# A change to a kernel

A Trainium2 kernel in raw Bass. Each change is traced through the code before it is run; then its result is given, and at the end why.

## The inputs

The reference program's inputs, by name, type and shape:

~~~text
x: float32 [6250, 128]
src: int32 [106250]
dst: int32 [106250]
edge_weight: float32 [106250]
L0_gnn_W1: float32 [257, 128]
L0_gnn_b1: float32 [128]
L0_gnn_W2: float32 [128, 128]
L0_gnn_b2: float32 [128]
L0_gnn_U1: float32 [256, 128]
L0_gnn_c1: float32 [128]
L0_gnn_U2: float32 [128, 128]
L0_gnn_c2: float32 [128]
L1_gnn_factors: float32 [6250, 128]
L1_gnn_Wm: float32 [256, 128]
L1_gnn_bm: float32 [128]
L1_gnn_Wc: float32 [256, 128]
L1_gnn_bc: float32 [128]
L2_gnn_W: float32 [4, 128, 32]
L2_gnn_a_l: float32 [4, 32]
L2_gnn_a_r: float32 [4, 32]
L3_gnn_W_in: float32 [2, 128, 128]
L3_gnn_W_out: float32 [2, 128, 128]
~~~

## The kernel

This version passes the check below. Parts that the changes do not touch are left out, as marked.

~~~python
from contextlib import ExitStack
import concourse.bass as bass
from concourse import mybir
P = 128
E = 106250
N = 6250
F = 128
HEADS = 4
HID = F // HEADS
EB = 512
CT = EB // P
NB = -(-E // EB)
NB += -NB % CT
EP = NB * EB
T = EP // P
TC = -(-T // P)
TL = T - (TC - 1) * P
NG = -(-N // EB)
NT = NG * CT
NP = NT * P
NR = -(-N // P)
CLEARED = (0, 16, 32)
GROUP_TILES = [min(CT, NR - g * CT) for g in range(NG)]
# ... lines 24 to 30 stand in the diff
ACT = mybir.ActivationFunctionType
F32 = mybir.dt.float32
BF16 = mybir.dt.bfloat16
I32 = mybir.dt.int32
# ... lines 35 to 58 left out
def gnn_program(nc, a, out):
    ctx = ExitStack()
    def sb(name, shape, dt=F32):
        return ctx.enter_context(nc.sbuf_tensor(name, shape, dt))
# ... lines 63 to 68 left out
    with ctx:
# ... lines 70 to 72 left out
        dst_d = dram("dst_rows", [T, P])
        last_dst_d = dram("tile_last_dst", [1, T])
        last_first_d = dram("tile_last_first", [1, T], BF16)
# ... lines 76 to 80 left out
        send_d = dram("sender_table", [NR * P, F])
# ... lines 82 to 85 left out
        scan_d = dram("scan_rows", [EP, F])
        att_scan_d = dram("attention_scan_rows", [EP, F + HEADS])
        ident = sb("ident", [P, P])
        x_nm = sb("x_nm", [P, NT, F])
        xT = sb("xT", [P, NP])
        src_cols = sb("src_cols", [P, T], I32)
        rank_cols = sb("rank_cols", [P, T])
        need_i = [sb(f"need_i{j}", [1, NG], I32) for j in range(3)]
# ... lines 94 to 99 stand in the diff
        w1 = sb("w1", [P, 2, F]); w1w = sb("w1w", [1, F]); b1 = sb("b1", [P, 1])
        w2 = sb("w2", [P, F]); b2 = sb("b2", [P, F])
        u1 = sb("u1", [P, 2, F]); c1 = sb("c1", [P, 1]); u2 = sb("u2", [P, F]); c2 = sb("c2", [P, F])
        wm = sb("wm", [P, 2, F]); bm = sb("bm", [P, 1]); wc = sb("wc", [P, 2, F]); bc = sb("bc", [P, 1])
# ... lines 104 to 106 left out
        gath_all = sb("gath", [P, 2 * STRETCH, CT, F + HEADS])
        gath = [gath_all[:, s, :, :] for s in range(2 * STRETCH)]
        gath_flat = gath_all[:, :, :, :].rearrange("p s c f -> p (s c f)")
        joint = [gath_flat[:, s * CT * 2 * F:(s + 1) * CT * 2 * F].rearrange("p (c f) -> p c f", f=2 * F) for s in range(RING)]
        factor = [gath_flat[:, s * CT * F:(s + 1) * CT * F].rearrange("p (c f) -> p c f", f=F) for s in range(SLOTS)]
# ... lines 112 to 121 left out
        RT = STRETCH * CT
        NS = NB // STRETCH
        over_head = sb("over_head", [P, RT * P])
        spare = [over_head[:, r * CT * F:(r + 1) * CT * F].rearrange("p (c f) -> p c f", f=F) for r in range(RT // CT)]
        tile_of = sb("tile_of", [P, RT]); head_of = sb("head_of", [P, HEADS]); head_ofT = sb("head_ofT", [HEADS, P])
        bar_c = sb("bar_c", [P, NS, P], BF16); first_c = sb("first_c", [P, NS, P], BF16); last_bar = sb("last_bar", [HEADS, T], BF16)
# ... lines 128 to 140 left out
        bank = [ps(f"bank{k}") for k in range(8)]
        agg, aggT, y_nm, prod = recv[0:2], scan, recv[2:4], [sb(f"prod{s}", [P, EB]) for s in range(2)]
        xT_new, recv_o = den, same
        firsts = x_new
        v_done = sem("v_done")
        a_done = sem("a_done")
        node_got = [sem(f"node_got{g}") for g in range(NG)]
# ... lines 148 to 178 left out
        gathered = [sem(f"gathered{s}") for s in range(RING)]
        e_gath_free = sem("e_gath_free")
        factor_out = [sem(f"factor_out{s}") for s in range(RING)]
        recv_in = [sem(f"recv_in{s}") for s in range(SLOTS)]
# ... lines 183 to 189 left out
        e_scan = sem("e_scan"); e_scan_free = sem("e_scan_free")
        e_back = sem("e_back"); e_back_free = sem("e_back_free")
        e_rows = sem("e_rows")
        stored = [sem(f"stored{s}") for s in range(SLOTS)]
        t_cb_free = sem("t_cb_free"); t_gath_free = sem("t_gath_free")
        rank_in = [sem(f"rank_in{h}") for h in range(2)]; e_rank_free = sem("e_rank_free")
# ... lines 196 to 200 left out
        with ExitStack() as pctx:
# ... lines 202 to 204 left out
            def carve(where, shape, dt=F32):
                n = shape[0] * (shape[1] if len(shape) > 1 else 1)
                words = n // {BF16: 2, U8: 4}.get(dt, 1)
# ... lines 208 to 228 left out
            end_f = psb("end_f", [P, NT])
# ... lines 230 to 250 left out
            full = (TC - 1) * P
            rest = E // P - full
            left = E % P
            with nc.Block() as block:
                @block.sync
                def _(sp):
                    sp.wait_ge(filled, 3)
                    sp.sem_inc(filled, -3)
                    for r, t in ((dst_r, a["dst"]), (src_r, a["src"])):
                        sp.dma_start(r[:, 0:TC - 1, :], t[0:full * P].rearrange("(c p k) -> p c k", p=P, k=P)).then_inc(loaded, 16)
# ... lines 261 to 334 left out
                def _(act):
# ... lines 336 to 355 left out
                    def keep_turned(q, s):
                        act.wait_ge(fac_turned, 1)
                        act.sem_inc(fac_turned, -1)
                        act.activation(hid[s % 2][:, :], bank[5 + s % 2][:, :], ACT.Copy).then_inc(facT, 1)
                    def store(q, s):
# ... lines 361 to 365 left out
                        act.activation(rows[s % 2][:, :, 0:F], bank[7][:, :].rearrange("p (t f) -> p t f", f=F), ACT.Copy).then_inc(a_done, 1)
# ... lines 367 to 379 left out
                def _(pool):
                    pool.memset(dst_r[:, TC - 1, :], N).then_inc(filled, 1)
                    pool.memset(src_r[:, TC - 1, :], 0).then_inc(filled, 1)
                    pool.memset(prev_r[:, 1:TC], N).then_inc(p_done, 1)
                    pool.memset(prev_r[:, 0:1], -1).then_inc(p_done, 1)
                    pool.memset(ident[:, :], 0.0).then_inc(p_done, 1)
                    pool.memset(eps[:, :], LN_EPS).then_inc(p_done, 1)
                    pool.memset(over_head[:, :], 0.0).then_inc(p_done, 1)
                    pool.memset(tail[:, :], float(EP)).then_inc(p_done, 1)
                    pool.iota(node_i[:, :], pattern=[[P, NT]], base=0, channel_multiplier=1).then_inc(p_done, 1)
# ... lines 390 to 392 left out
                    pool.affine_select(out=ident[:, :], in_=ident[:, :], compare_op=ALU.not_equal, fill=1.0, base=0,
                                       pattern=[[-1, P]], channel_multiplier=1).then_inc(ident_done, 1)
                    pool.affine_select(out=over_head[:, :], in_=over_head[:, :], compare_op=ALU.not_equal, fill=1.0, base=0,
                                       pattern=[[-1, RT * HEADS], [0, HID]], channel_multiplier=1).then_inc(ident_done, 1)
                    for g in range(4):
                        pool.wait_ge(tiles_ready, 1)
                        pool.sem_inc(tiles_ready, -1)
                        for t in range(quarter[g], quarter[g + 1]):
                            pool.indirect_dma_start(out=found[:, t, :], out_offset=None, in_=dst_d[:, :],
                                                    in_offset=bass.IndirectOffsetOnAxis(ap=tiles_i[:, t:t + 1], axis=0)).then_inc(found_in[g], 16)
                @block.vector
                def _(v):
                    def chain(ins):
                        ins.then_inc(v_done, 1)
                        v.wait_ge(v_done, 1)
                        v.sem_inc(v_done, -1)
# ... lines 409 to 430 left out
                    v.tensor_tensor(goes[:, :, 1:P], dst_f[:, :, 1:P], dst_f[:, :, 0:P - 1], ALU.is_equal).then_inc(v_done, 1)
                    v.tensor_tensor(goes[:, :, 0], dst_f[:, :, 0], prev_f[:, :], ALU.is_equal).then_inc(v_done, 1)
# ... lines 433 to 437 left out
                    for c in range(TC):
                        v.tensor_tensor_scan(rank_f[:, c, :], begins[:, c, :], begins[:, c, :], 0.0, ALU.add, ALU.max).then_inc(v_done, 1)
# ... lines 440 to 448 left out
                    for c in range(TC):
# ... lines 450 to 453 left out
                        v.tensor_copy(rank_cols[:, c * P:c * P + n], bank[c % 2][:, P:P + n]).then_inc(turn_free, 1)
# ... lines 455 to 470 left out
                    def count_tiles(lo, hi):
                        v.sem_inc(v_done, 1)
                        with v.Fori(lo // 2, hi // 2) as q:
                            for u in range(2):
                                v.wait_ge(v_done, 1)
                                v.sem_inc(v_done, -1)
                                v.tensor_scalar(junk[u][:, :], lasts[:, :], node_f[:, bass.ds(q * 2 + u, 1)], None, ALU.is_lt, ALU.add,
                                                accum_out=tiles[:, bass.ds(q * 2 + u, 1)]).then_inc(v_done, 1)
# ... lines 479 to 483 left out
                    def count_inside(lo, hi, g):
                        v.wait_ge(found_in[g], 16 * (hi - lo))
                        v.sem_inc(v_done, 1)
                        with v.Fori(lo // 2, hi // 2) as q:
                            for u in range(2):
                                v.wait_ge(v_done, 1)
                                v.sem_inc(v_done, -1)
                                v.tensor_scalar(junk[u][:, 0:P], found[:, bass.ds(q * 2 + u, 1), :], node_f[:, bass.ds(q * 2 + u, 1)], None, ALU.is_lt, ALU.add,
                                                accum_out=inside[:, bass.ds(q * 2 + u, 1)]).then_inc(v_done, 1)
# ... lines 493 to 499 left out
                    chain(v.scalar_tensor_tensor(start_f[:, :], tiles[:, :], float(P), inside[:, :], ALU.mult, ALU.add))
                    v.sem_inc(start_ready, 1)
                    chain(v.tensor_scalar(need_f[:, 0:NG - 1], start_f[0:1, CT:NT:CT], 1.0, float(EB - 1), ALU.max, ALU.add))
                    chain(v.tensor_copy(need_i[0][:, 0:NG - 1], need_f[:, 0:NG - 1]))
                    chain(v.tensor_scalar(need_i[0][:, 0:NG - 1], need_i[0][:, 0:NG - 1], EB.bit_length() - 1, None, ALU.logical_shift_right))
                    for j in (1, 2):
                        chain(v.tensor_scalar(need_i[j][:, 0:NG - 1], need_i[0][:, 0:NG - 1], NB - CLEARED[j], None, ALU.max))
                    v.wait_ge(turned, 1)
                    v.sem_inc(turned, -1)
                    chain(v.tensor_copy(start_t[:, :], bank[2][0:NT, 0:P]))
# ... lines 510 to 512 left out
                    chain(v.tensor_copy(end_f[:, :], bank[3][:, 0:NT]))
                    chain(v.tensor_tensor(lone[:, :], end_f[:, :], start_f[:, :], ALU.subtract))
                    chain(v.tensor_scalar(mask[:, :], lone[:, :], 1.0, None, ALU.min))
                    chain(v.tensor_scalar(inv_deg[:, :], lone[:, :], 1.0, None, ALU.max))
                    chain(v.reciprocal(inv_deg[:, :], inv_deg[:, :]))
# ... lines 518 to 523 stand in the diff
                    chain(v.tensor_tensor(lone[:, :], lone[:, :], node_f[:, :], ALU.add))
                    chain(v.tensor_copy(start_i[:, :], lone[:, :]))
                    for at in (start_i, end_i):
                        v.tensor_scalar(node_i[:, :], at[:, :], P - 1, 2, ALU.bitwise_and, ALU.logical_shift_left).then_inc(v_done, 1)
                        v.tensor_scalar(tiles_i[:, :], at[:, :], 7, CT - 1, ALU.logical_shift_right, ALU.bitwise_and).then_inc(v_done, 1)
# ... lines 529 to 534 left out
                def _(pe):
# ... lines 536 to 538 left out
                    for c in range(TC):
# ... lines 540 to 542 left out
                        pe.transpose(bank[c % 2][:, 0:P], src_f[:, c, :], ident[:, :])
                        pe.transpose(bank[c % 2][:, P:2 * P], rank_f[:, c, :], ident[:, :]).then_inc(turned, 1)
                    pe.wait_ge(heads_ready, 1)
                    pe.sem_inc(heads_ready, -1)
                    pe.transpose(bank[4][0:HEADS, 0:P], head_of[:, :], ident[:, :]).then_inc(turned, 1)
# ... lines 548 to 556 left out
                    def product(q, s):
# ... lines 558 to 561 left out
                        for c in range(CT):
                            ins = pe.matmul(bank[7][:, c * P:(c + 1) * P], hid[s % 2][:, c * P:(c + 1) * P], wm[:, 1, :], start=True, stop=True)
# ... lines 564 to 567 left out
                    pe.transpose(bank[2][0:NT, 0:P], start_f[:, :], ident[:, :]).then_inc(turned, 1)
                    pe.wait_ge(end_in, 16)
                    pe.sem_inc(end_in, -16)
                    pe.transpose(bank[3][:, 0:NT], end_t[:, :], ident[0:NT, 0:NT]).then_inc(turned, 1)
                    pe.wait_ge(turn_free, 2)
                    pe.sem_inc(turn_free, -2)
        t_gathered = [sem(f"t_gathered{s}") for s in range(2 * STRETCH)]
# ... lines 575 to 585 left out
        t_carryT = sem("t_carryT")
        t_dlastT = sem("t_dlastT")
        t_dcarryT = sem("t_dcarryT")
        t_sumT = sem("t_sumT")
# ... lines 590 to 596 stand in the diff
            norm = k in (1, 2, 3, 5)
            turn = k in (0, 1, 2, 3)
            makes_recv = k in (0, 1, 2)
            by_matmul = k in (0, 1, 2)
            wx, wa = {1: (u1[:, 0, :], u1[:, 1, :]), 2: (wc[:, 0, :], wc[:, 1, :]), 4: (w_in[:, 0, :], w_in[:, 1, :]),
                      5: (w_out[:, 0, :], w_out[:, 1, :])}.get(k, (None, None))
            back = u2 if k == 1 else ident
# ... lines 604 to 606 left out
            from_d = att_scan_d if k == 3 else scan_d
            to_d = {0: joint_d[:, 0:F], 2: att_d, 3: send_d, 4: send_d}.get(k)
            to_w = F + HEADS if k == 2 else F
            agg_ps, hid_ps, rows_ps, x_ps, tab_ps = bank[0:2], bank[2], bank[4:6], bank[6], bank[7]
# ... lines 611 to 613 left out
            ring = spare if k == 1 else [gath[j] for j in range(NG)] if k == 3 else gath[RING:2 * STRETCH] if k >= 4 else gath[SLOTS:2 * STRETCH]
            checked = (3, 7, 11) if k == 2 else (3, 7) if k == 3 else (3,)
            need = need_i[{1: 1, 3: 2}.get(k, 0)]
            got_before, scattered_before = started["node"], started["scatter"]
            tiles_of = [sum(GROUP_TILES[s::2]) for s in range(2)]
            def tiles(q, s):
                lo = (2 * q + s) * CT
                return slice(lo, lo + GROUP_TILES[2 * q + s])
            def nodes(q, s):
                return slice(tiles(q, s).start * P, tiles(q, s).stop * P)
# ... lines 624 to 630 stand in the diff
                    if k == 3:
                        pool.wait_ge(t_gath_free, 1)
                        pool.sem_inc(t_gath_free, -1)
                    elif g >= len(ring):
                        pool.wait_ge(n_gath_free, 1)
                        pool.sem_inc(n_gath_free, -1)
# ... lines 637 to 643 stand in the diff
                    for c in range(GROUP_TILES[2 * q + s]):
                        t = (2 * q + s) * CT + c
                        pool.indirect_dma_start(out=(first_score_d if k == 2 else first_d)[:, :],
                                                out_offset=bass.IndirectOffsetOnAxis(ap=start_i[:, t:t + 1], axis=0),
                                                in_=(score_o if k == 2 else recv_o)[s][:, c, :], in_offset=None).then_inc(scattered[s], 16)
                work = [(0, gather)] * gathers + [(8 if gathers else 0, scatter)] * makes_recv
                if work:
                    straight(NG, 2, *work)
                if makes_recv:
                    pool.wait_ge(n_recv_all, 1)
                    pool.sem_inc(n_recv_all, -1)
# ... lines 655 to 661 stand in the diff
                def store_table(q, s):
                    sp.wait_ge(n_tab, 1)
                    sp.sem_inc(n_tab, -1)
                    rows_d = to_d[nodes(q, s), :].rearrange("(t p) f -> p t f", p=P)
                    rows_s = x_nm[:, tiles(q, s), :] if k == 3 else {4: y_nm}.get(k, rows)[s][:, 0:GROUP_TILES[2 * q + s], 0:to_w]
# ... lines 667 to 672 left out
                def store_out(q, s):
# ... lines 674 to 676 left out
                    whole = min(CT, N // P - g * CT)
                    if whole:
                        sp.dma_start(out[g * EB:g * EB + whole * P, :].rearrange("(t p) f -> p t f", p=P), x_nm[:, g * CT:g * CT + whole, :]).then_inc(out_done, 16)
                    if whole < CT and N % P:
                        sp.dma_start(out[N - N % P:N, :], x_nm[0:N % P, N // P, :]).then_inc(out_done, 16)
                work = [(0, store_table)] * (to_d is not None) + [(0, store_receivers)] * makes_recv + [(0, store_out)] * (k == 5)
                if k == 0:
# ... lines 684 to 687 left out
                    sp.dma_start(scan_d[EP - CLEARED[1] * EB:EP, :].rearrange("(p r) f -> p r f", p=P),
                                 zero_c[:, :].unsqueeze(1).to_broadcast([P, CLEARED[1] * CT, F])).then_inc(cleared, 16)
                    per = T * HEADS // P
                    sp.dma_start(first_score_d[0:EP, :].rearrange("(p r) f -> p (r f)", p=P).rearrange("p (r f) -> p r f", f=P),
                                 low_c[:, :].unsqueeze(1).to_broadcast([P, per, P])).then_inc(cleared, 16)
                if k == 2:
                    flat = att_scan_d[EP - CLEARED[2] * EB:EP, :].rearrange("(p r) f -> p (r f)", p=P)
                    sp.dma_start(flat.rearrange("p (r f) -> p r f", f=P), zero_c[:, :].unsqueeze(1).to_broadcast([P, CLEARED[2] * CT * (F + HEADS) // P, P])).then_inc(cleared, 16)
# ... lines 696 to 701 left out
                if k == 5:
                    sp.wait_ge(out_done, 16 * (NG + (N % EB > P)))
            def vector(v):
                def chain(ins, n=1):
                    ins.then_inc(v_done, 1)
                    v.wait_ge(v_done, n)
                    v.sem_inc(v_done, -n)
                def tiled(t, w):
                    return t[:, 0:w * F].rearrange("p (t f) -> p t f", f=F)
                def aggregate(q, s):
# ... lines 712 to 716 left out
                    v.wait_ge(node_got[g], 16 * w * (got_before + 1))
# ... lines 718 to 773 left out
                def normalize(q, s):
# ... lines 775 to 779 left out
                    for c in range(w):
                        v.tensor_scalar(x[:, c, :], y[:, c, :], mv[s][:, c, 0:1], rstd[:, c:c + 1], ALU.subtract, ALU.mult).then_inc(v_done, 1)
# ... lines 782 to 830 left out
                def chain(ins):
                    ins.then_inc(a_done, 1)
                    act.wait_ge(a_done, 1)
                    act.sem_inc(a_done, -1)
# ... lines 835 to 934 left out
        def edge_phase(k):
# ... lines 936 to 942 left out
            def gpsimd(pool):
                def gather(q, s):
                    pool.wait_ge(e_gath_free, 1)
                    pool.sem_inc(e_gath_free, -1)
                    if k == 1 and q > 0:
                        pool.wait_ge(factor_out[s], 16)
                        pool.sem_inc(factor_out[s], -16)
                    for c in range(CT):
                        t = (q * RING + s) * CT + c
                        pool.indirect_dma_start(out=landed[s][:, c, 0:width], out_offset=None, in_=table[:, :],
                                                in_offset=bass.IndirectOffsetOnAxis(ap=src_cols[:, t:t + 1], axis=0)).then_inc(gathered[s], 16)
                straight(NB, RING, (0, gather))
                if k == 1:
                    for s in range(RING):
                        pool.wait_ge(factor_out[s], 16)
                        pool.sem_inc(factor_out[s], -16)
            def sync(sp):
                if expands:
                    sp.wait_ge(n_scat_all, 1)
                    sp.sem_inc(n_scat_all, -1)
                    sp.wait_ge(firsts_got, 16 * (firsts_before + TC))
                    by_tile = first_d[0:EP, :].rearrange("(b p c) f -> b p c f", p=P, c=CT)
                    for c in range(TC):
                        n = P if c < TC - 1 else TL
                        sp.dma_start(by_tile[c * P // CT:(c * P + n) // CT, 0, :, :], firsts[c // CT][0:n, c % CT, :]).then_inc(n_first_out, 16)
                    sp.wait_ge(n_first_out, 16 * TC)
                    sp.sem_inc(n_first_out, -16 * TC)
                def load(q, s):
                    sp.wait_ge(e_meta_free, 1)
                    sp.sem_inc(e_meta_free, -1)
                    if s % 2 == 0:
                        sp.wait_ge(e_rank_free, 1)
                        sp.sem_inc(e_rank_free, -1)
                        sp.dma_start(rank_pair[s // 2][:, :], rank_d[0, part(q, s // 2, SLOTS // 2, 2 * EB)].partition_broadcast(P)).then_inc(rank_in[s // 2], 16)
                    sp.dma_start(meta[s][:, :], meta_d[1, part(q, s, SLOTS, EB)].partition_broadcast(P)).then_inc(meta_in[s], 16)
                    sp.wait_ge(e_recv_free, 1)
                    sp.sem_inc(e_recv_free, -1)
                    sp.dma_start(recv[s][:, :, :], first_d[part(q, s, SLOTS, EB), :].rearrange("(p c) f -> p c f", c=CT)).then_inc(recv_in[s], 16)
                    sp.dma_start(wrow[s][:, :], weight_d[:, part(q, s, SLOTS, EB)]).then_inc(recv_in[s], 16)
                if expands:
                    steps(sp, NB, SLOTS, (0, load))
            def tensor(pe):
                def senders(q, s):
                    r = s % SLOTS
                    if expands:
                        pe.wait_ge(recv_in[r], 32)
                        pe.sem_inc(recv_in[r], -32)
# ... lines 990 to 995 left out
                    pe.wait_ge(gathered[s], (q + 1) * (16 * CT) + 16 * CT * rounds * before)
# ... lines 997 to 1014 left out
                def turn_back(q, s):
                    pe.wait_ge(e_scan, 1)
                    pe.sem_inc(e_scan, -1)
# ... lines 1018 to 1023 left out
            def scalar(act):
                def chain(ins):
                    ins.then_inc(a_done, 1)
                    act.wait_ge(a_done, 1)
                    act.sem_inc(a_done, -1)
                def hidden(q, s):
# ... lines 1030 to 1034 left out
                    act.wait_ge(gathered[s], (q + 1) * (16 * CT) + 16 * CT * rounds * before)
                    act.dma_start(factor_rows_d[part(q, s, RING, EB), :].rearrange("(p c) f -> p c f", c=CT), joint[s][:, :, F:2 * F]).then_inc(factor_out[s], 16)
# ... lines 1037 to 1041 left out
                def keep_rows(q, s):
# ... lines 1043 to 1046 left out
                    if not (isinstance(q, int) and q == 0 and s < SLOTS):
                        act.wait_ge(stored[r], 16)
                        act.sem_inc(stored[r], -16)
# ... lines 1050 to 1052 left out
                    act.dma_start(scan_d[part(q, s, RING, EB), :].rearrange("(p c) f -> p c f", c=CT), rows_flat[r][:, :, :]).then_inc(stored[r], 16)
                def load(q, s):
# ... lines 1055 to 1057 left out
                    act.dma_start(meta[r][:, :], meta_d[0, part(q, s, RING, EB)].partition_broadcast(P)).then_inc(meta_in[r], 16)
                steps(act, NB, RING, *[(0, hidden)] * expands, (3 if expands else 5, keep_rows), *[(0, load)] * (not expands))
                for s in range(SLOTS):
                    act.wait_ge(stored[s], 16)
                    act.sem_inc(stored[s], -16)
                    act.sem_inc(e_kept, 1)
            def vector(v):
# ... lines 1065 to 1068 left out
                def chain(ins):
                    ins.then_inc(v_done, 1)
                    v.wait_ge(v_done, 1)
                    v.sem_inc(v_done, -1)
                def same_receiver(q, s):
                    if s % 2 == 0:
                        v.wait_ge(rank_in[s // 2], 16)
                        v.sem_inc(rank_in[s // 2], -16)
                    v.wait_ge(e_same_free, 1)
                    v.sem_inc(e_same_free, -1)
                    for c in range(CT):
                        ins = v.tensor_scalar(same[s % 2][:, c, :], rank[s][:, c * P:(c + 1) * P], rank_cols[:, part(q, s * CT + c, SLOTS * CT, 1)], None, ALU.is_equal)
                    ins.then_inc(e_same, 1)
                def reduce(q, s):
# ... lines 1083 to 1089 left out
                    src = (msg_ps if expands else pre_ps)[s % 2][:, :]
                    go_on = meta[s][:, :]
                    chain(v.tensor_tensor_scan(scan[s % 2][:, :], go_on, src, scan[1 - s % 2][:, EB - 1:EB],
                                               ALU.add if expands else ALU.mult, ALU.max if expands else ALU.add))
                    v.sem_inc(e_msg_free if expands else e_pre_free, 1)
                    v.sem_inc(e_meta_free, 1)
                    v.sem_inc(e_scan, 1)
                if expands:
                    steps(v, NB, SLOTS, (0, same_receiver), (2, reduce))
                else:
# ... lines 1100 to 1105 stand in the diff
            firsts_before, scatters = started["firsts"], started["scatter"]
            def gpsimd(pool):
                pool.memset(over_head[:, :], 0.0).then_inc(over_cleared, 1)
                pool.wait_ge(over_cleared, 1)
                pool.sem_inc(over_cleared, -1)
                pool.affine_select(out=over_head[:, :], in_=over_head[:, :], compare_op=ALU.not_equal, fill=1.0, base=0,
                                   pattern=[[-1, RT * HEADS], [0, HID]], channel_multiplier=1).then_inc(over_made, 1)
            def sync(sp):
                sp.wait_ge(n_scat_all, 1)
                sp.sem_inc(n_scat_all, -1)
                sp.wait_ge(firsts_got, 16 * (firsts_before + TC))
                by_tile = first_d[0:EP, :].rearrange("(b p c) f -> b p c f", p=P, c=CT)
                for c in range(TC):
                    n = P if c < TC - 1 else TL
                    sp.dma_start(by_tile[c * P // CT:(c * P + n) // CT, 0, :, :], firsts[c // CT][0:n, c % CT, :]).then_inc(n_first_out, 16)
                sp.wait_ge(n_first_out, 16 * TC)
                sp.sem_inc(n_first_out, -16 * TC)
                def load(q, s):
                    sp.wait_ge(e_recv_free, 1)
                    sp.sem_inc(e_recv_free, -1)
                    if s % 2 == 0:
                        sp.wait_ge(e_rank_free, 1)
                        sp.sem_inc(e_rank_free, -1)
                        sp.dma_start(rank_pair[s // 2][:, :], rank_d[0, part(q, s // 2, SLOTS // 2, 2 * EB)].partition_broadcast(P)).then_inc(rank_in[s // 2], 16)
                    sp.dma_start(meta[s][0:1, :], meta_d[0:1, part(q, s, SLOTS, EB)]).then_inc(recv_in[s], 16)
                    sp.dma_start(recv[s][:, :, :], first_d[part(q, s, SLOTS, EB), :].rearrange("(p c) f -> p c f", c=CT)).then_inc(recv_in[s], 16)
                    sp.dma_start(factor[s][:, :, :], factor_rows_d[part(q, s, SLOTS, EB), :].rearrange("(p c) f -> p c f", c=CT)).then_inc(recv_in[s], 16)
                def store(q, s):
                    sp.wait_ge(e_rows, 1)
                    sp.sem_inc(e_rows, -1)
                    sp.dma_start(scan_d[part(q, s, SLOTS, EB), :].rearrange("(p c) f -> p c f", c=CT), rows_flat[s][:, :, :]).then_inc(stored[s], 16)
                steps(sp, NB, SLOTS, (0, load), (7, store))
            def tensor(pe):
                def senders(q, s):
                    pe.wait_ge(e_same, 1)
                    pe.sem_inc(e_same, -1)
                    if s % 2:
                        pe.sem_inc(e_rank_free, 1)
                    pe.wait_ge(e_pre_free, 1)
                    pe.sem_inc(e_pre_free, -1)
                    b = pre_ps[s % 2]
                    for c in range(CT):
                        o = b[:, c * P:(c + 1) * P]
                        pe.matmul(o, factor[s][:, c, :], ident[:, :], start=True, stop=False, is_transpose=True)
                        ins = pe.matmul(o, recv[s][:, c, :], same_ring[s][:, c, :], start=False, stop=True)
                    ins.then_inc(e_pre, 1)
                def go_row(q, s):
                    pe.wait_ge(recv_in[s], 48)
                    pe.sem_inc(recv_in[s], -48)
                    pe.wait_ge(e_go_free, 1)
                    pe.sem_inc(e_go_free, -1)
                    pe.matmul(go_ps[s % 2][:, :], ones_row[:, :], meta[s][0:1, :], start=True, stop=True).then_inc(e_go, 1)
                def turn_back(q, s):
                    pe.wait_ge(e_scan, 1)
                    pe.sem_inc(e_scan, -1)
                    pe.wait_ge(e_back_free, 1)
                    pe.sem_inc(e_back_free, -1)
                    for c in range(CT):
                        ins = pe.transpose(back_ps[s % 2][:, c * P:(c + 1) * P], scan[s % 2][:, c * P:(c + 1) * P], ident[:, :])
                    ins.then_inc(e_back, 1)
                steps(pe, NB, SLOTS, (0, go_row), (0, senders), (2, turn_back))
            def scalar(act):
                def chain(ins):
                    ins.then_inc(a_done, 1)
                    act.wait_ge(a_done, 1)
                    act.sem_inc(a_done, -1)
                def hidden(q, s):
                    act.wait_ge(e_pre, 1)
                    act.sem_inc(e_pre, -1)
                    act.sem_inc(e_recv_free, 1)
                    act.sem_inc(e_same_free, 1)
                    act.wait_ge(e_hid_free, 1)
                    act.sem_inc(e_hid_free, -1)
                    chain(act.activation(hid[s % 2][:, :], pre_ps[s % 2][:, :], ACT.Relu, bias=bm[:, 0:1]))
                    act.sem_inc(e_pre_free, 1)
                    act.sem_inc(e_hid, 1)
                def keep_rows(q, s):
                    act.wait_ge(e_back, 1)
                    act.sem_inc(e_back, -1)
                    act.sem_inc(e_scan_free, 1)
                    if not (isinstance(q, int) and q == 0):
                        act.wait_ge(stored[s], 16)
                        act.sem_inc(stored[s], -16)
                        act.sem_inc(e_kept, 1)
                    chain(act.activation(rows_flat[s][:, :, :], back_ps[s % 2][:, :].rearrange("p (c f) -> p c f", f=F), ACT.Copy))
                    act.sem_inc(e_back_free, 1)
                    act.sem_inc(e_rows, 1)
                steps(act, NB, SLOTS, (0, hidden), (2, keep_rows))
                for s in range(SLOTS):
                    act.wait_ge(stored[s], 16)
                    act.sem_inc(stored[s], -16)
                    act.sem_inc(e_kept, 1)
            def vector(v):
# ... lines 1199 to 1202 left out
                def chain(ins):
                    ins.then_inc(v_done, 1)
                    v.wait_ge(v_done, 1)
                    v.sem_inc(v_done, -1)
                def same_receiver(q, s):
                    if s % 2 == 0:
                        v.wait_ge(rank_in[s // 2], 16)
                        v.sem_inc(rank_in[s // 2], -16)
                    v.wait_ge(e_same_free, 1)
                    v.sem_inc(e_same_free, -1)
                    v.tensor_tensor(same_ring[s][:, :, :], rank[s][:, :].rearrange("p (c e) -> p c e", e=P),
                                    rank_cols[:, part(q, s, SLOTS, CT)].unsqueeze(2).to_broadcast([P, CT, P]), ALU.is_equal).then_inc(e_same, 1)
                def reduce(q, s):
# ... lines 1216 to 1224 left out
                    v.sem_inc(e_scan, 1)
# ... lines 1226 to 1229 left out
        def attention_phase():
# ... lines 1231 to 1234 left out
            def gpsimd(pool):
                def gather(q, s):
                    pool.wait_ge(t_gath_free, 1)
                    pool.sem_inc(t_gath_free, -1)
                    for c in range(CT):
                        t = (q * U + s) * CT + c
                        pool.indirect_dma_start(out=gath[s][:, c, :], out_offset=None, in_=att_d[:, :],
                                                in_offset=bass.IndirectOffsetOnAxis(ap=src_cols[:, t:t + 1], axis=0)).then_inc(t_gathered[s], 16)
                straight(NB, U, (0, gather))
            def sync(sp):
                sp.wait_ge(n_scat_all, 1)
                sp.sem_inc(n_scat_all, -1)
                sp.wait_ge(firsts_got, 16 * (firsts_before + TC))
                by_tile = first_score_d[0:EP, :].rearrange("(b p c) f -> b p c f", p=P, c=CT)
                for c in range(TC):
                    n = P if c < TC - 1 else TL
                    sp.dma_start(by_tile[c * P // CT:(c * P + n) // CT, 0, :, :], first_scores[0:n, c, :]).then_inc(n_first_out, 16)
                sp.wait_ge(n_first_out, 16 * TC)
                sp.sem_inc(n_first_out, -16 * TC)
                def load(q, b):
                    if not (isinstance(q, int) and q == 0):
                        sp.wait_ge(t_hold_free, 1)
                        sp.sem_inc(t_hold_free, -1)
                    sp.dma_start(score_in[b][:, :, :], first_score_d[part(q, b, 2, SB * EB), :].rearrange("(b p c) f -> p b (c f)", p=P, c=CT)).then_inc(t_score_in[b], 16)
                steps(sp, NS, 2, (0, load))
# ... lines 1260 to 1313 left out
            def scalar(act):
                def chain(ins):
                    ins.then_inc(a_done, 1)
                    act.wait_ge(a_done, 1)
                    act.sem_inc(a_done, -1)
# ... lines 1319 to 1348 left out
                def keep_rows(q, s):
                    act.wait_ge(e_back, 1)
                    act.sem_inc(e_back, -1)
                    if not (isinstance(q, int) and q * U + s < SLOTS):
                        act.wait_ge(stored[s % SLOTS], 16)
                        act.sem_inc(stored[s % SLOTS], -16)
# ... lines 1355 to 1360 left out
                    act.dma_start(att_scan_d[part(q, s, U, EB), :].rearrange("(p c) f -> p c f", c=CT), rows[s % SLOTS][:, :, :]).then_inc(stored[s % SLOTS], 16)
                steps(act, NB, U, (11, keep_rows), (9, keep_weighted), (0, scores), (1, stretch), phase=SB // 2)
                for s in range(SLOTS):
                    act.wait_ge(stored[s], 16)
                    act.sem_inc(stored[s], -16)
                    act.sem_inc(e_kept, 1)
            def vector(v):
# ... lines 1368 to 1370 left out
                def chain(ins):
                    ins.then_inc(v_done, 1)
                    v.wait_ge(v_done, 1)
                    v.sem_inc(v_done, -1)
# ... lines 1375 to 1384 left out
                def stretch(q, s):
# ... lines 1386 to 1404 left out
                    v.reduce_sum(max_c[:, 0:1], spread[:, 0:R], mybir.AxisListType.X).then_inc(v_done, 1)
# ... lines 1406 to 1410 left out
                    v.scalar_tensor_tensor(drop_c[:, :], max_c[:, 0:P], -1e9, bar, ALU.max, ALU.add).then_inc(v_done, 1)
# ... lines 1412 to 1417 left out
                    v.tensor_tensor_scan(sum_in[:, :], factor_c[b][:, :], weight_c[:, :], 0.0, ALU.mult, ALU.add).then_inc(v_done, 1)
                    v.tensor_tensor_scan(left_c[:, :], factor_c[b][:, :], zero_c[:, :], 1.0, ALU.mult, ALU.add).then_inc(v_done, 1)
                    v.wait_ge(v_done, 2)
                    v.sem_inc(v_done, -2)
                    v.tensor_scalar(spread[:, 0:R], tile_of[:, :], sum_in[:, P - 1:P], None, ALU.mult).then_inc(v_done, 1)
                    v.tensor_scalar(spread[:, R:2 * R], tile_of[:, :], left_c[:, P - 1:P], None, ALU.mult).then_inc(v_done, 1)
# ... lines 1424 to 1437 left out
                    v.reduce_sum(carried[:, :], spread[:, 0:R], mybir.AxisListType.X).then_inc(v_done, 1)
# ... lines 1439 to 1443 left out
                def weigh(q, s):
# ... lines 1445 to 1447 left out
                    v.tensor_tensor(wh_rows, wh_rows, w, ALU.mult).then_inc(t_weighted, 1)
                def add_up(q, s):
# ... lines 1450 to 1454 left out
                    v.sem_inc(e_scan, 1)
# ... lines 1456 to 1458 left out
        def run(*programs):
# ... lines 1460 to 1479 left out
                        vector(v)
        run(node_phase(0))
        for k in range(1, 6):
            if k == 2:
# ... lines 1484 to 1489 stand in the diff
                started["firsts"] += TC
            run(sweep, node_phase(k))
_INS = ['x', 'src', 'dst', 'edge_weight', 'L0_gnn_W1', 'L0_gnn_b1', 'L0_gnn_W2', 'L0_gnn_b2', 'L0_gnn_U1', 'L0_gnn_c1',
        'L0_gnn_U2', 'L0_gnn_c2', 'L1_gnn_factors', 'L1_gnn_Wm', 'L1_gnn_bm', 'L1_gnn_Wc', 'L1_gnn_bc', 'L2_gnn_W',
        'L2_gnn_a_l', 'L2_gnn_a_r', 'L3_gnn_W_in', 'L3_gnn_W_out']
def kernel(**inputs):
# ... lines 1496 to 1505 left out
    out = nc.dram_tensor("out_0_dram", (N, F), F32, kind="ExternalOutput").ap()
# ... lines 1507 to 1509 left out
~~~

## The check

Each version is built for the chip and then run in the instruction-level simulator with its race detector on. The run must end, and the outputs must be finite and agree with the reference within bounds. A version can fail by a data race, a semaphore race, a deadlock, NaN or inf, wrong values, a read of memory that it has not written, or a refusal by the build. The simulator fills memory that was never written with NaN and refuses most reads of bytes that still belong to an earlier tile.

## Change 1, to the kernel above

~~~diff
--- before.py
+++ after.py
@@ -24,7 +24,9 @@
 SLOTS = 4
 RING = 8
 STRETCH = 8
-assert NB % (2 * STRETCH) == 0 and STRETCH * CT * 4 == P
+TR = 2 * CT
+RUNS = T // TR
+assert RUNS % SLOTS == 0 and T % TR == 0 and NB % (2 * STRETCH) == 0 and STRETCH * CT * 4 == P
 BIG = 3.0e38
 LN_EPS = 1e-5
 ALU = mybir.AluOpType
@@ -94,6 +96,7 @@
         first_dst = sb("first_dst", [P, TC], I32)
         start_i = sb("start_i", [P, NT], I32)
         end_i = sb("end_i", [P, NT], I32)
+        end_row = sb("end_row", [P, NT], I32)
         mask = sb("mask", [P, NT])
         inv_deg = sb("inv_deg", [P, NT])
         eps = sb("eps", [P, 1])
@@ -518,6 +521,7 @@
                     chain(v.tensor_tensor(inv_deg[:, :], inv_deg[:, :], mask[:, :], ALU.mult))
                     chain(v.tensor_scalar(end_f[:, :], end_f[:, :], -1.0, 0.0, ALU.add, ALU.max))
                     chain(v.tensor_copy(end_i[:, :], end_f[:, :]))
+                    chain(v.tensor_copy(end_row[:, :], end_f[:, :]))
                     chain(v.tensor_scalar(node_f[:, :], node_f[:, :], float(EP), None, ALU.add))
                     chain(v.tensor_tensor(lone[:, :], start_f[:, :], node_f[:, :], ALU.subtract))
                     chain(v.tensor_tensor(lone[:, :], lone[:, :], mask[:, :], ALU.mult))
@@ -590,7 +594,20 @@
         t_below = sem("t_below")
         t_exp_v = sem("t_exp_v")
         t_exp_p = sem("t_exp_p")
-        started = {"node": 0, "scatter": 0, "firsts": 0, "edge": 0}
+        run_rows = [gath_flat[:, s * TR * F:(s + 1) * TR * F].rearrange("p (c f) -> p c f", f=F) for s in range(SLOTS)]
+        src_run, dst_run = over_head[:, 0:T].bitcast(I32), over_head[:, T:2 * T].bitcast(I32)
+        goes_on, goes_in = over_head[:, 2 * T:3 * T], over_head[:, T:2 * T]
+        dst_flat, flat_zero = over_head[:, 3 * T:4 * T], gath_flat[:, RING * CT * (F + HEADS):RING * CT * (F + HEADS) + T]
+        words = [over_head[:, 4 * T + i:4 * T + i + 1] for i in range(6)]
+        before_run, run_start, lead_end = (w.bitcast(I32) for w in words[0:3])
+        before_f, start_run, lead_len = words[3:6]
+        whole_all = over_head[:, 4 * T + P:4 * T + 2 * P]
+        whole_row = over_head[:, 4 * T + 2 * P:4 * T + 3 * P]
+        lead_rows, carries = prod[0][:, 0:F], prod[1][:, 0:P + 1]
+        run_filled, run_loaded, whole_ready, whole_turned = recv_in
+        lead_in, lead_out = rank_in
+        lead_summed, last_turned, carries_made, carries_turned = factor_out[0:4]
+        started = {"node": 0, "scatter": 0, "firsts": 0, "edge": 0, "mean": 0}
         def node_phase(k):
             gathers = 1 <= k <= 5
             dense = k in (1, 2, 4, 5)
@@ -624,7 +641,7 @@
             def gpsimd(pool):
                 def gather(q, s):
                     g = 2 * q + s
-                    if g == 0 or g - 1 in checked:
+                    if k <= 3 and (g == 0 or g - 1 in checked):
                         upto = min([c for c in checked if c >= g], default=NG - 1)
                         pool.wait_ge(e_kept, pool.value_load(need[0:1, upto:upto + 1], min_val=1, max_val=NB) if upto < NG - 1 else NB)
                         pool.sem_inc(n_rows_kept, 1)
@@ -637,7 +654,7 @@
                     for c in range(GROUP_TILES[g]):
                         t = g * CT + c
                         pool.indirect_dma_start(out=ring[g % len(ring)][:, c, 0:width], out_offset=None, in_=from_d[:, :],
-                                                in_offset=bass.IndirectOffsetOnAxis(ap=end_i[:, t:t + 1], axis=0)).then_inc(node_got[g], 16)
+                                                in_offset=bass.IndirectOffsetOnAxis(ap=(end_i if k <= 3 else end_row)[:, t:t + 1], axis=0)).then_inc(node_got[g], 16)
                 def scatter(q, s):
                     pool.wait_ge(n_recv_sc, 1)
                     pool.sem_inc(n_recv_sc, -1)
@@ -655,7 +672,7 @@
                     for c in range(TC):
                         pool.indirect_dma_start(out=first_scores[:, c, :] if k == 2 else firsts[c // CT][:, c % CT, :], out_offset=None, in_=(score_d if k == 2 else recv_d)[:, :],
                                                 in_offset=bass.IndirectOffsetOnAxis(ap=first_dst[:, c:c + 1], axis=0)).then_inc(firsts_got, 16)
-                if gathers:
+                if 1 <= k <= 3:
                     pool.sem_inc(e_kept, -NB)
                     pool.sem_inc(n_rows_kept, -1 - len(checked))
             def sync(sp):
@@ -1100,6 +1117,105 @@
                     steps(v, NB, SLOTS, (0, reduce))
             started["edge"] += 1
             return gpsimd, sync, tensor, scalar, vector
+        def mean_phase(k):
+            m = started["mean"]
+            summed_before = (T - 1) * m
+            gathered_before, stored_before = 16 * CT * (NB // RING) * (1 + m), 16 * (RUNS // SLOTS) * m
+            def run_row(t):
+                return run_rows[t // TR % SLOTS][:, t % TR, :]
+            by_run = scan_d[:, :].rearrange("(p t) f -> p t f", p=P)
+            def gpsimd(pool):
+                if m == 0:
+                    pool.memset(src_run[:, :], 0).then_inc(run_filled, 1)
+                    pool.memset(dst_run[:, :], N).then_inc(run_filled, 1)
+                    pool.memset(before_run[:, :], -1).then_inc(run_filled, 1)
+                    pool.iota(run_start[:, :], pattern=[[0, 1]], base=0, channel_multiplier=T).then_inc(run_filled, 1)
+                    pool.wait_ge(run_loaded, 16 * 5)
+                for t in range(T):
+                    j = t // TR
+                    if t % TR == 0 and j >= SLOTS:
+                        pool.wait_ge(e_scan, summed_before + (j - SLOTS + 1) * TR)
+                        pool.wait_ge(stored[j % SLOTS], stored_before + 16 * (j // SLOTS))
+                    pool.indirect_dma_start(out=run_row(t), out_offset=None, in_=send_d[:, :],
+                                            in_offset=bass.IndirectOffsetOnAxis(ap=src_run[:, t:t + 1], axis=0)).then_inc(gathered[t // CT % RING], 16)
+                for s in range(SLOTS):
+                    pool.wait_ge(stored[s], stored_before + 16 * (RUNS // SLOTS))
+                pool.indirect_dma_start(out=lead_rows[:, :], out_offset=None, in_=scan_d[:, :],
+                                        in_offset=bass.IndirectOffsetOnAxis(ap=lead_end[:, :], axis=0)).then_inc(lead_in, 16)
+                pool.wait_ge(lead_summed, m + 1)
+                pool.indirect_dma_start(out=scan_d[:, :], out_offset=bass.IndirectOffsetOnAxis(ap=lead_end[:, :], axis=0),
+                                        in_=lead_rows[:, :], in_offset=None).then_inc(lead_out, 16)
+                pool.wait_ge(lead_out, 16 * (m + 1))
+            def sync(sp):
+                if m == 0:
+                    sp.wait_ge(run_filled, 4)
+                    full = E // T
+                    for t, name in ((src_run, "src"), (dst_run, "dst")):
+                        sp.dma_start(t[0:full, :], a[name][0:full * T].rearrange("(p t) -> p t", t=T)).then_inc(run_loaded, 16)
+                        sp.dma_start(t[full:full + 1, 0:E - full * T], a[name][full * T:E].rearrange("(p t) -> p t", p=1)).then_inc(run_loaded, 16)
+                    with nc.allow_non_contiguous_dma("one word of each run"):
+                        sp.dma_start(before_run[1:P, :], a["dst"][0:(P - 1) * T].rearrange("(p t) -> p t", t=T)[:, T - 1:T]).then_inc(run_loaded, 16)
+                for j in range(RUNS):
+                    sp.wait_ge(e_scan, summed_before + (j + 1) * TR - 1)
+                    sp.dma_start(by_run[:, j * TR:(j + 1) * TR, :], run_rows[j % SLOTS]).then_inc(stored[j % SLOTS], 16)
+            def tensor(pe):
+                if m == 0:
+                    pe.wait_ge(whole_ready, 1)
+                    pe.matmul(bank[2][:, 0:P], whole_all[:, :], ident[:, :], start=True, stop=True).then_inc(whole_turned, 1)
+                pe.wait_ge(e_scan, summed_before + T - 1)
+                pe.transpose(bank[0][:, 0:P], run_row(T - 1), ident[:, :]).then_inc(last_turned, 1)
+                pe.wait_ge(carries_made, m + 1)
+                pe.transpose(bank[1][:, 0:P], carries[:, 0:P], ident[:, :]).then_inc(carries_turned, 1)
+            def scalar(act):
+                pass
+            def vector(v):
+                def chain(ins):
+                    ins.then_inc(v_done, 1)
+                    v.wait_ge(v_done, 1)
+                    v.sem_inc(v_done, -1)
+                if m == 0:
+                    v.wait_ge(run_loaded, 16 * 5)
+                    v.memset(flat_zero[:, :], 0.0).then_inc(v_done, 1)
+                    v.memset(carries[:, 0:1], 0.0).then_inc(v_done, 1)
+                    v.tensor_copy(before_f[:, :], before_run[:, :]).then_inc(v_done, 1)
+                    v.tensor_copy(start_run[:, :], run_start[:, :]).then_inc(v_done, 1)
+                    v.tensor_copy(dst_flat[:, :], dst_run[:, :]).then_inc(v_done, 1)
+                    v.wait_ge(v_done, 5)
+                    v.sem_inc(v_done, -5)
+                    v.tensor_tensor(goes_on[:, 1:T], dst_flat[:, 1:T], dst_flat[:, 0:T - 1], ALU.is_equal).then_inc(v_done, 1)
+                    v.tensor_tensor(goes_on[:, 0:1], dst_flat[:, 0:1], before_f[:, :], ALU.is_equal).then_inc(v_done, 1)
+                    v.wait_ge(v_done, 2)
+                    v.sem_inc(v_done, -2)
+                    chain(v.tensor_copy(goes_in[:, :], goes_on[:, :]))
+                    chain(v.memset(goes_in[:, 0:1], 1.0))
+                    chain(v.tensor_tensor_scan(dst_flat[:, :], goes_in[:, :], flat_zero[:, :], 1.0, ALU.mult, ALU.add))
+                    chain(v.reduce_sum(lead_len[:, :], dst_flat[:, :], mybir.AxisListType.X))
+                    v.tensor_tensor(start_run[:, :], start_run[:, :], lead_len[:, :], ALU.add).then_inc(v_done, 1)
+                    v.tensor_scalar(lead_len[:, :], lead_len[:, :], float(T), None, ALU.is_equal).then_inc(v_done, 1)
+                    v.wait_ge(v_done, 2)
+                    v.sem_inc(v_done, -2)
+                    chain(v.tensor_scalar(start_run[:, :], start_run[:, :], -1.0, None, ALU.add))
+                    chain(v.tensor_copy(lead_end[:, :], start_run[:, :]))
+                    chain(v.tensor_tensor(lead_len[:, :], lead_len[:, :], goes_on[:, 0:1], ALU.mult))
+                    v.tensor_copy(whole_all[:, :], lead_len[:, 0:1].to_broadcast([P, P])).then_inc(whole_ready, 1)
+                    v.wait_ge(whole_turned, 1)
+                    chain(v.tensor_copy(whole_row[:, :], bank[2][:, 0:P]))
+                for t in range(T):
+                    if t % CT == 0:
+                        v.wait_ge(gathered[t // CT % RING], gathered_before + 16 * CT * (t // (CT * RING) + 1))
+                    if t > 1:
+                        v.wait_ge(e_scan, summed_before + t - 1)
+                    if t > 0:
+                        v.scalar_tensor_tensor(run_row(t), run_row(t - 1), goes_on[:, t:t + 1], run_row(t), ALU.mult, ALU.add).then_inc(e_scan, 1)
+                v.wait_ge(e_scan, summed_before + T - 1)
+                v.wait_ge(last_turned, m + 1)
+                v.tensor_tensor_scan(carries[:, 1:P + 1], whole_row[:, :], bank[0][:, 0:P], 0.0, ALU.mult, ALU.add).then_inc(carries_made, 1)
+                v.wait_ge(lead_in, 16 * (m + 1))
+                v.wait_ge(carries_turned, m + 1)
+                v.scalar_tensor_tensor(lead_rows[:, :], bank[1][:, 0:P], goes_on[:, 0:1], lead_rows[:, :], ALU.mult, ALU.add).then_inc(lead_summed, 1)
+            started["edge"] += 1
+            started["mean"] += 1
+            return gpsimd, sync, tensor, scalar, vector
         def relation_phase():
             same_ring = [same[0], same[1]] + [d[:, :].rearrange("p (c e) -> p c e", e=P) for d in den]
             pre_ps, back_ps, go_ps = bank[0:2], bank[4:6], bank[6:8]
@@ -1484,6 +1600,8 @@
                 sweep = relation_phase()
             elif k == 3:
                 sweep = attention_phase()
+            elif k >= 4:
+                sweep = mean_phase(k)
             else:
                 sweep = edge_phase(k)
             if k <= 3:
~~~

### Trace

1. Hunks in order.
- Constants: TR = 8, RUNS = T // TR, new asserts.
- `end_row` [128, 52] I32 is added and filled beside `end_i`.
- Aliases: `run_rows`, `flat_zero` in `gath_flat`; `src_run`, `dst_run`, `goes_on`, words, `whole_all`, `whole_row` in `over_head`; `lead_rows`, `carries` in `prod`; ten semaphores borrowed from `recv_in`, `rank_in`, `factor_out`.
- Node gather: for k >= 4 the `e_kept` wait, the `n_rows_kept` increments and both decrements go; the offset becomes `end_row`.
- `mean_phase` replaces `edge_phase` for k = 4, 5. It uses banks 0, 1, 2, `e_scan`, `gathered`, `stored`.

2. Sizes. NB = 208, EP = 106496, T = 832, RUNS = 104; 104 % 4 = 0, 832 % 8 = 0, 208 % 16 = 0, so the asserts hold. `over_head` has 32*128 = 4096 words: 4T = 3328, words to 3334, `whole_all` 3456-3584, `whole_row` 3584-3712. `gath_flat` has 16*4*132 = 8448 words: `run_rows` 0-4096, `flat_zero` 4224-5056. No persistent pair overlaps. `goes_in` shares words T:2T with `dst_run`, which was already copied to `dst_flat` under a wait. `end_row` costs 208 bytes a partition.

3. Loading. Four Pool instructions raise `run_filled` to 4 and SP waits for 4 before any load. full = 127, remainder 106250 - 105664 = 586, so row 127 keeps pads 0 and N in its last 246 columns. Five DMAs give `run_loaded` 80, the value that Pool and Vector wait for. Vector's reads of `run_start` and `before_run` are ordered through SP. `before_run[p]` is dst[p*T-1], with -1 at p = 0. Are the borrowed semaphores zero? `recv_in` is taken down by 32 or 48 per block, `rank_in` by 16 per pair of blocks, `factor_out` by the edge gather and its tail; on the printed lines all balance.

4. Gather ring. Runs 0-3 issue freely. At j = 4 Pool waits `e_scan` >= 8 and `stored[0]` >= 16. Count 8 means tile 8 is summed, and tile 8's instruction is the last reader of tile 7, the last tile of run 0. The store of run 0 is covered by `stored[0]`. At j = 50: `e_scan` >= 376 covers tiles 368-375 of run 46, and `stored[2]` >= 192 is twelve stores (2, 6, ..., 46). At j = 103: 800 and 16*25. All match.

5. Can `gathered` be met by mixed increments? The edge phase leaves 64*26 = 1664, equal to `gathered_before` at m = 0. Block b and block b+8 share a semaphore, but the latter lies four runs later and is issued only after Vector has passed the wait for b. Each wait needs all four DMAs' 16. At m = 1 the base is 3328, again exact.

6. Vector loop. t = 0 only waits. t = 1 computes tile0*goes_on[1] + tile1. t = 2 waits `e_scan` >= 1. The Trainium skill's page on VectorE says back-to-back instructions do not make a same-engine read-after-write safe; here the completion increment and the wait supply the order at every t. The total is 831, which SP reaches at j = 103 with 104*8-1 = 831, and PE also. At m = 1 everything shifts by 831.

7. Stores against writes: SP reads run j after its last tile is summed; Vector afterwards only reads that tile. Run 103's last tile is read by PE and by the store, and no later gather in this phase writes it.

8. Arithmetic across runs. The product scan yields ones over the leading segment, whose sum is its length; `lead_end` = p*T + length - 1 lies inside run p, so scatter indices are unique. `whole` is length == T times `goes_on[:, 0]`. The matmul gives `whole_all.T @ ident`, hence whole[p] in column p on every partition. The scan writes carries[p+1] = whole[p]*carries[p] + last[p]. Transposed back, run p receives carries[p], gated by `goes_on[:, 0:1]`. A segment crossing several whole runs is handled. A carry of zero rewrites the same value.

9. `carries[:, 0:1]` is cleared only at m = 0. Could node 4 spoil it before m = 1? Lines of node work are left out. Column 0 reaches only run 0 after the transpose, whose `goes_on` is dst[0] == -1, which is 0. Any finite leftover is multiplied away.

10. PSUM. Bank 2 is read before PE's later work, since PE reaches node code only after `carries_made`, which Vector issues later. Bank 0 is free after `carries_made`. Bank 1 is read by the last Vector instruction, whose `lead_summed` gates Pool's scatter, `lead_out`, the node gathers and so aggregation. Each two-input Vector instruction has at most one PSUM tensor, and all start at partition 0. ScalarE has nothing here and runs ahead into node code, where its input comes through waits on others.

11. DRAM. Removing `e_kept` for k >= 4: what orders scan_d? Pool waits `stored[s]` for 26*16 on all four slots before the lead gather, then `lead_summed`, then `lead_out`, then issues node gathers. The skill's DMA page asks for exactly such a completion wait between dependent DMAs. Node gathers land in slots 8-15, words 4224 on; `flat_zero` is finished by then.

12. `end_row` copies `end_f` after max(end-1, 0) and before the tile permutation of `end_i`. by_run stores edge p*T+t at row p*T+t, natural order, so unpermuted indices are right. Values are below 2^24. Empty nodes read finite row 0 or another written row and are masked by `inv_deg`. All 106496 rows are stored.

13. `n_rows_kept`: the increments and the decrement are both limited to k <= 3, and `e_kept` -NB likewise, so counts balance. No reader of `n_rows_kept` is printed; one could be in left-out lines.

14. Block boundary. Pool's memset of `over_head` at m = 0 has no wait on attention's readers. `relation_phase` opens with the same unguarded memset after node 1 used `spare` there, so it rests on the order that `run` gives, whose lines are left out. `rank_in` now takes Pool DMA increments after SP ones; the Trainium skill does not say that this is forbidden, and the values are zero at the switch.

15. Weighing. No printed fault was found. The riskiest access is the node gather of scan_d without `e_kept`, closed by `pool.wait_ge(lead_out, 16 * (m + 1))` behind the `stored` waits. Remaining risk lies in a possible unseen reader of `n_rows_kept` and in semaphore reuse. The forecast is a pass.

Verdict before the run: it passes the check (chance of passing: 77 in 100).

### Result

The version passed the check. It also gave the right result on a Trainium2 chip.

## Why change 1 passed

A near version failed with a data race:

~~~text
RaceCondition: Single-core race (core 0)
WRITE(gath) without proper synchronization with prior op WRITE(gath) which is DVE instruction #3403, but this WRITE is only synchronized with DVE instructions through #3402. The current op is SDMA packets on SWDGE queue 0 (qPoolDynamic) engines 0,1,2,3,4,5,6,7,8,9,10,11,12,13,14,15 (#2031 on engine 0).
Prior Instruction I-23847 : DVE Memset wait:S[recv_in1]>=80 out=[dt.float32@gath_set:[[8448, 128], [1, 832]]] mode=Const constant=0  update:S[v_done]++1
[cut]
~~~

From that version to this one:

~~~diff
--- before.py
+++ after.py
@@ -598,5 +598,5 @@
         src_run, dst_run = over_head[:, 0:T].bitcast(I32), over_head[:, T:2 * T].bitcast(I32)
         goes_on, goes_in = over_head[:, 2 * T:3 * T], over_head[:, T:2 * T]
-        dst_flat, flat_zero = over_head[:, 3 * T:4 * T], gath_flat[:, 0:T]
+        dst_flat, flat_zero = over_head[:, 3 * T:4 * T], gath_flat[:, RING * CT * (F + HEADS):RING * CT * (F + HEADS) + T]
         words = [over_head[:, 4 * T + i:4 * T + i + 1] for i in range(6)]
         before_run, run_start, lead_end = (w.bitcast(I32) for w in words[0:3])
~~~

The easiest place to break is the zero operand of the scan that measures each leading segment. At `m == 0` Pool and Vector are released by the same count, `run_loaded` at `16 * 5` = 80. Pool then issues the gathers of runs 0 to 3 with no further wait, and they fill words 0 to 4096 of `gath_flat`. Vector meanwhile clears `flat_zero` and later reads it in `v.tensor_tensor_scan(dst_flat[:, :], goes_in[:, :], flat_zero[:, :], ...)`. Nothing orders the two engines there, so only disjoint bytes keep it right. The line now starts `flat_zero` at `RING * CT * (F + HEADS)` = 4224, and it ends at 5056, past the rings.

The near version used `gath_flat[:, 0:T]`, inside `run_rows[0]` (words 0 to 1024). Its message names exactly that pair: the DVE Memset of 832 words of `gath`, released by `recv_in1` >= 80 (`run_loaded`), against a write of `gath` from the Pool DMA queue that was synchronized only through DVE #3402.

The new place overlaps slots 8 and 9 of `gath`, where node phase 4 gathers. Those gathers follow `lead_out`, which follows `lead_summed`, which Vector issues after the scan. The rule, that two unordered writes must not share bytes, comes from the message; the addresses come from the code.

The trace in hindsight. The forecast was right. Step 2 decided it, with `run_rows` at 0-4096 and `flat_zero` at 4224-5056; step 4 showed that runs 0-3 issue without a wait, and step 11 covered the later gathers into slots 8-15. Step 15 ranked the reads of `scan_d` above the `flat_zero` placement, which the near run shows to be a live risk. Step 14 rested on the left-out lines of `run`, and steps 9 and 13 on left-out lines that might use `prod` and `n_rows_kept`; the pass in the simulator and the right result on the chip show no fault from any of them.

To carry over. When scratch for one engine is aliased into a buffer that another engine's DMAs fill, and both start on the same semaphore count, compute the word ranges of the scratch and of every DMA slot that can be issued before the scratch is last read.
